# A change to a kernel

A Trainium2 kernel in Tile. Each change is traced through the code before it is run; then its result is given, and at the end why.

## The inputs

From the reference program:

~~~python
kernel_name = 'mk_adj_preln_d2_adj_512_76e627'
~~~

The reference program's inputs, by name, type and shape:

~~~text
x: float32 [4096, 512]
adj: float32 [4096, 4096]
L0_gnn_W: float32 [512, 512]
L1_gnn_weight: float32 [512, 512]
L1_gnn_bias: float32 [512]
L1_gnn_node_w: float32 [512, 1]
L1_gnn_edge_w: float32 [512, 512]
~~~

## The kernel

This version passes the check below. Parts that the changes do not touch are left out, as marked.

~~~python
from contextlib import ExitStack
import concourse.bass as bass
import concourse.tile as tile
from concourse import bass_isa, mybir
from concourse._compat import with_exitstack
from concourse.masks import make_identity
F32 = mybir.dt.float32
BF16 = mybir.dt.bfloat16
U32 = mybir.dt.uint32
I32 = mybir.dt.int32
AF = mybir.ActivationFunctionType
ALU = mybir.AluOpType
AX = mybir.AxisListType
PSUM = bass.MemoryType.PSUM
DRAM = bass.MemoryType.DRAM
P = 128
EPS = 1e-10
CLIP = 1.0 - 1e-7
LN_EPS = 1e-5
NEG_BIG = -9000000000000000.0
GROUPS = [0, 14, 11, 10, 9, 8, 8, 8, 7, 7] + [6] * 8 + [5] * 11 + [4] * 3
SHARED = [0, 4, 3] + [2] * 6 + [1] * 23
LANE_CAPS = (120, 64, 56, 48)
Z_MIN, Z_MAX = 1e-20, 1e30
E_MAX = 80.0
TINY = 1e-30
ATANH_CLIP = 8.317766166719343
class RowMath:
    def __init__(self, nc, pool):
        self.nc, self.pool = nc, pool
    def tile(self, tag, T):
        W = T if T < 4 else -(-T // 8) * 8
        return self.pool.tile([P, W], F32, tag=f"{tag}{W}", name=tag)[:, :T]
    def sqrt(self, v, T):
        nc = self.nc
        s = self.tile("sq_s", T)
        nc.scalar.activation(s, v, AF.Sqrt)
        r = self.tile("sq_r", T)
        nc.vector.reciprocal(r, s)
        q = self.tile("sq_q", T)
        nc.vector.scalar_tensor_tensor(q, v, 0.5, r, ALU.mult, ALU.mult)
        o = self.tile("sq_o", T)
        nc.vector.scalar_tensor_tensor(o, s, 0.5, q, ALU.mult, ALU.add)
        return o
    def norm(self, sumsq, T):
        m = self.tile("nm", T)
        self.nc.vector.tensor_scalar(m, sumsq, EPS * EPS, None, ALU.max)
        return self.sqrt(m, T)
    def artanh_clipped(self, n, T):
        nc = self.nc
        z = self.tile("at_z", T)
        nc.vector.tensor_scalar(z, n, CLIP, None, ALU.min)
        d = self.tile("at_d", T)
        nc.vector.tensor_scalar(d, z, -1.0, 1.0, ALU.mult, ALU.add)
        nc.vector.reciprocal(d, d)
        q = self.tile("at_q", T)
        nc.vector.scalar_tensor_tensor(q, z, 1.0, d, ALU.add, ALU.mult)
        ln = self.tile("at_ln", T)
        nc.scalar.activation(ln, q, AF.Ln)
        big = self.tile("at_big", T)
        nc.vector.tensor_scalar(big, ln, 0.5, None, ALU.mult)
        z2 = self.tile("at_z2", T)
        nc.vector.tensor_mul(z2, z, z)
        p = self.tile("at_p", T)
        nc.vector.tensor_scalar(p, z2, 1.0 / 13.0, None, ALU.mult)
        for k in (11, 9, 7, 5, 3):
            pn = self.tile("at_p", T)
            nc.vector.scalar_tensor_tensor(pn, p, 1.0 / k, z2, ALU.add, ALU.mult)
            p = pn
        o = self.tile("at_o", T)
        nc.vector.scalar_tensor_tensor(o, p, 1.0, z, ALU.add, ALU.mult)
        large = self.tile("at_l", T)
# ... lines 73 to 75 left out
    def tanh(self, v, T):
        o = self.tile("th", T)
        self.nc.scalar.activation(o, v, AF.Tanh)
        return o
    def mul(self, a, b, T, tag="ml"):
        o = self.tile(tag, T)
        self.nc.vector.tensor_mul(o, a, b)
        return o
    def recip(self, a, T, tag="rc"):
        o = self.tile(tag, T)
        self.nc.vector.reciprocal(o, a)
        return o
# ... lines 88 to 100 left out
):
    nc = tc.nc
    N, D = x.shape
    NT = N // P
    DC = D // P
    T4 = 4
    NG = NT // T4
    T2 = 2
    JB = 4
    CB = 512
    NCB = N // CB
    KC = CB // P
    AB = 1024
    LAG = 2
    const = ctx.enter_context(tc.tile_pool(name="const", bufs=1))
    res = ctx.enter_context(tc.tile_pool(name="res", bufs=1))
    wstack = ctx.enter_context(ExitStack())
    wpool = wstack.enter_context(tc.tile_pool(name="wpool", bufs=1, side="right"))
    small = ctx.enter_context(tc.tile_pool(name="small", bufs=4))
    psum = ctx.enter_context(tc.tile_pool(name="psum", bufs=1, space=PSUM))
    dram = ctx.enter_context(tc.tile_pool(name="dram", bufs=1, space=DRAM))
    def bank(tag, bufs):
        return psum.tile([P, CB], F32, tag=tag, name=tag, bufs=bufs)
# ... lines 124 to 127 left out
    def load_weight(tag, w):
        t = wpool.tile([P, DC, D], F32, tag=tag, name=tag)
        nc.sync.dma_start(t, w.rearrange("(c p) f -> p c f", p=P))
        return t
    ident = const.tile([P, P], F32, tag="ident", name="ident")
# ... lines 133 to 135 left out
    for g in range(NG):
        xt = res.tile([P, T4, D], F32, tag=f"x{g}", name=f"x{g}")
        nc.sync.dma_start(xt, x[g * T4 * P : (g + 1) * T4 * P, :].rearrange("(t p) d -> p t d", p=P))
        x_sb.append(xt)
    def layernorm(pool, xs, T, bufs):
        st = small.tile([P, T, nc.vector.BN_STATS_DIM], F32, tag=f"st{T}", name="st")
        mv = small.tile([P, T, nc.vector.BN_AGGR_DIM], F32, tag=f"mv{T}", name="mv")
# ... lines 143 to 148 left out
        z = pool.tile([P, T, D], F32, tag="z", name="z", bufs=bufs)
# ... lines 150 to 154 left out
    def relu_transposed(pool, z, T):
        hT = pool.tile([P, DC, T * P], F32, tag="hT", name="hT", bufs=2)
        for c in range(DC):
            tp = bank("tp", 2)
            for t in range(T):
                nc.tensor.transpose(tp[:, t * P : (t + 1) * P], z[:, t, c * P : (c + 1) * P], ident)
            nc.scalar.activation(hT[:, c, :], tp[:, : T * P], AF.Relu)
        return hT
    x1_dram = []
    with tc.tile_pool(name="ab", bufs=1) as ab:
        Y = [ab.tile([P, T2, D], F32, tag=f"Y{g}", name=f"Y{g}") for g in range(NT // T2)]
        G = [ab.tile([P, T2, 2], F32, tag=f"G{g}", name=f"G{g}") for g in range(NT // T2)]
        for g in range(NT // T2):
# ... lines 168 to 171 left out
            for t in range(T2):
                junk = ab.tile([P, D], F32, tag="junk", name="junk", bufs=2)
# ... lines 174 to 178 left out
            for t in range(T2):
# ... lines 180 to 185 left out
                junk = ab.tile([P, D], F32, tag="junk", name="junk", bufs=2)
# ... lines 187 to 199 left out
            for t in range(T2):
                nc.vector.tensor_scalar(Y[g][:, t, :], Y[g][:, t, :], s[:, t : t + 1], None, ALU.mult)
                junk = ab.tile([P, D], F32, tag="junk", name="junk", bufs=2)
# ... lines 203 to 213 left out
        for g in range(NT // T2):
# ... lines 215 to 217 left out
            for b in range(NT // JB):
                at_sb = ab.tile([P, JB, T2 * P], F32, tag="adjT", name="adjT", bufs=6)
# ... lines 220 to 230 left out
            da = small.tile([P, T2, 2], F32, tag="da", name="da")
# ... lines 232 to 242 left out
            tm = ab.tile([P, T2, D], F32, tag="tm", name="tm", bufs=2)
            sq = row_scalars("sq", T2)
            for t in range(T2):
                nc.scalar.activation(tm[:, t, :], nom[t], AF.Copy, scale=rd[:, t : t + 1])
                junk = ab.tile([P, D], F32, tag="junk", name="junk", bufs=2)
# ... lines 248 to 264 left out
            for t in range(T2):
                nc.scalar.activation(tm[:, t, :], tm[:, t, :], AF.Relu, scale=lc[:, t : t + 1])
                junk = ab.tile([P, D], F32, tag="junk", name="junk", bufs=2)
# ... lines 268 to 277 left out
            xd = dram.tile([P, T2, D], F32, tag=f"x1_{g}", name=f"x1_{g}")
            nc.gpsimd.dma_start(xd, xs)
            x1_dram.append(xd)
    cd = ctx.enter_context(tc.tile_pool(name="cd", bufs=1))
    hhT = [cd.tile([P, DC, T4 * P], F32, tag=f"hhT{g}", name=f"hhT{g}") for g in range(NG)]
    natt = cd.tile([P, NT], F32, tag="natt", name="natt")
    adj_sb = {}
    def load_adj(r):
        adj_sb[r] = []
        for b in range(N // AB):
            a = cd.tile([P, AB], F32, tag="adj", name="adj", bufs=6)
            nc.sync.dma_start(a, adj[r * P : (r + 1) * P, b * AB : (b + 1) * AB])
            adj_sb[r].append(a)
    with tc.tile_pool(name="c", bufs=1) as cp:
        nw = cp.tile([P, D], F32, tag="nw", name="nw")
        nc.sync.dma_start(nw, node_w.rearrange("d one -> (d one)").partition_broadcast(P))
        logit = cp.tile([P, NT], F32, tag="logit", name="logit")
        load_adj(0)
        for g in range(NG):
            z = layernorm(cp, x_sb[g], T4, 1)
            for t in range(T4):
                junk = cp.tile([P, D], F32, tag="junk", name="junk", bufs=2)
# ... lines 300 to 325 left out
        nexp = cp.tile([P, NT], F32, tag="nexp", name="nexp")
# ... lines 327 to 332 left out
    dp = ctx.enter_context(tc.tile_pool(name="d", bufs=1))
    bias_sb = dp.tile([P, D], F32, tag="bias", name="bias")
    nc.sync.dma_start(bias_sb, bias.partition_broadcast(P))
    e_sb, neg_max, zsum, acc, x1 = {}, {}, {}, {}, {}
    def adj_cols(r, k):
        o = k * CB
        return adj_sb[r][o // AB][:, o % AB : o % AB + CB]
    def scores(r, k):
        if k == 0:
            e_sb[r] = []
            neg_max[r] = small.tile([P, NCB], F32, tag="cmax", name="cmax")
# ... lines 344 to 352 left out
        mask = dp.tile([P, CB], F32, tag="mask", name="mask", bufs=2)
        nc.vector.tensor_scalar(mask, adj_cols(r, k), 0.0, NEG_BIG, ALU.is_le, ALU.mult)
        e = dp.tile([P, CB], F32, tag="e", name="e", bufs=NCB + LAG + 2)
# ... lines 356 to 358 left out
    def softmax(r):
        nm = row_scalars("rmax", 1)
        nc.vector.tensor_reduce(nm, neg_max.pop(r), AX.X, ALU.max, negate=True)
        zsum[r] = small.tile([P, NCB], F32, tag="zsum", name="zsum")
        for k in range(NCB):
            e = e_sb[r][k]
            nc.scalar.activation(e, e, AF.Exp, bias=nm, accum_out=zsum[r][:, k : k + 1])
            nc.vector.tensor_mul(e, e, adj_cols(r, k))
    def attend(r, k):
        if k == 0:
            acc[r] = bank("sm", 2)
            x1[r] = dp.tile([P, D], F32, tag="x1", name="x1", bufs=2)
# ... lines 371 to 375 left out
        wT = dp.tile([P, CB], F32, tag="wT", name="wT", bufs=3)
# ... lines 377 to 386 left out
    def finish(r):
        zt = row_scalars("zt", 1)
        nc.vector.tensor_reduce(zt, zsum.pop(r), AX.X, ALU.add)
        co = mul(recip(zt, 1), natt[:, r : r + 1], 1, "co")
        o = dp.tile([P, D], F32, tag="o", name="o", bufs=2)
        nc.vector.scalar_tensor_tensor(o, acc.pop(r), co, x1.pop(r), ALU.mult, ALU.add)
        nc.gpsimd.dma_start(out[r * P : (r + 1) * P, :], o)
        e_sb.pop(r)
        adj_sb.pop(r)
# ... lines 396 to 421 left out
):
    nc = tc.nc
    N, D = x.shape
    NT = N // P
    DC = D // P
    T4 = 4
    T8 = 8
    NK = NT // T8
    CB = 512
    YD = D + 2
    YH = YD // 2
    HD = D + 1
    G, GM = GROUPS, SHARED
    NS = [G[t] - GM[t] for t in range(NT)]
    L1 = P // T8
    L2 = 4
    RUN = 4
    LW = N // L1
    OFF = RUN * L1
    BASE = N + T8 * OFF
    MARK = float(1 << 20)
    const = ctx.enter_context(tc.tile_pool(name="const", bufs=1))
    res = ctx.enter_context(tc.tile_pool(name="res", bufs=1))
    small = ctx.enter_context(tc.tile_pool(name="small", bufs=4))
    psum = ctx.enter_context(tc.tile_pool(name="psum", bufs=1, space=PSUM))
    dram = ctx.enter_context(tc.tile_pool(name="dram", bufs=1, space=DRAM))
    def bank(tag):
        return psum.tile([P, CB], F32, tag=tag, name=tag, bufs={"mm": 3, "acc": 4, "occ": 1}[tag])
# ... lines 450 to 452 left out
    def rsqrt(v, T, plus=0.0, low=None):
# ... lines 454 to 458 left out
        half = rm.pool.tile([P, W16], U32, tag="rs_h", name="rs_h")[:, :T]
        nc.vector.tensor_scalar(half, w.bitcast(U32), 1, None, ALU.logical_shift_right)
        guess = rm.pool.tile([P, W16], U32, tag="rs_g", name="rs_g")[:, :T]
        nc.vector.tensor_scalar(guess, half, -1.0, float(0x5F3759DF), ALU.mult, ALU.add)
        y = guess.bitcast(F32)
        for _ in range(3):
# ... lines 465 to 471 left out
    def norm(sumsq, T):
        r, w = rsqrt(sumsq, T, low=EPS * EPS)
        return mul(w, r, T, "nm"), r
    ident = const.tile([P, P], F32, tag="ident", name="ident")
    make_identity(nc, ident)
    off_diag = const.tile([P, P], BF16, tag="off_diag", name="off_diag")
    nc.vector.tensor_scalar(off_diag, ident, -1.0, 1.0, ALU.mult, ALU.add)
    ones = const.tile([P, 1], F32, tag="ones", name="ones")
    nc.vector.memset(ones, 1.0)
    code_col = const.tile([P, 1], F32, tag="code_col", name="code_col")
    nc.gpsimd.iota(code_col, [[0, 1]], base=P, channel_multiplier=1, allow_small_or_imprecise_dtypes=True)
    code = const.tile([P, 2 * P - 1], BF16, tag="code", name="code")
    nc.vector.memset(code, 0.0)
    nc.vector.tensor_copy(code[:, P - 1 : P], code_col)
    rows_of = const.tile([P, P], F32, tag="rows_of", name="rows_of")
    nc.gpsimd.iota(rows_of, [[1, P]], base=0, channel_multiplier=0, allow_small_or_imprecise_dtypes=True)
    rev = const.tile([P, LW], F32, tag="rev", name="rev")
# ... lines 489 to 495 left out
    K2 = P // L2
    share = const.tile([P, K2], F32, tag="share", name="share")
    nc.vector.tensor_reduce(share, ident.rearrange("p (m k) -> p k m", k=K2), AX.X, ALU.add)
    ones4 = const.tile([T4, P], F32, tag="ones4", name="ones4")
    nc.vector.memset(ones4, 1.0)
    tile_ids = const.tile([T4, T4, P], F32, tag="tile_ids", name="tile_ids")
# ... lines 502 to 504 left out
    of_tile = const.tile([T4, T4, P], F32, tag="of_tile", name="of_tile")
    nc.vector.tensor_scalar(of_tile, tile_ids, 0.0, None, ALU.is_equal)
    over = const.tile([P, 3 * NK + 1], F32, tag="over", name="over")
    nc.vector.memset(over, 0.0)
    good = const.tile([P, NT], F32, tag="good", name="good")
    diag = const.tile([P, NT], F32, tag="diag", name="diag")
    nc.gpsimd.memset(diag[:, 0:1], 0.0)
    neg_e = const.tile([P, NT], F32, tag="neg_e", name="neg_e")
    logit = const.tile([P, NT], F32, tag="logit", name="logit")
    natt = const.tile([P, NT], F32, tag="natt", name="natt")
    z_hub = const.tile([P, NT], F32, tag="z_hub", name="z_hub")
# ... lines 516 to 518 left out
    NG = g_off[NT]
    tile_of = const.tile([P, NG], F32, tag="tile_of", name="tile_of")
    limit = const.tile([P, NG], F32, tag="limit", name="limit")
# ... lines 522 to 525 left out
    row_0 = const.tile([P, NG], F32, tag="row_0", name="row_0")
    nc.vector.tensor_scalar(row_0, tile_of, float(P), None, ALU.mult)
    idx = const.tile([P, NG], U32, tag="idx", name="idx")
    idx_row = const.tile([P, NG], U32, tag="idx_row", name="idx_row")
    row_f = const.tile([P, NG], F32, tag="row_f", name="row_f")
    idx_v = const.tile([P, NG], U32, tag="idx_v", name="idx_v")
    idx_b = const.tile([P, NG], U32, tag="idx_b", name="idx_b")
    own_row = const.tile([P, NG], F32, tag="own_row", name="own_row")
    vals = const.tile([P, NG], F32, tag="vals", name="vals")
    nc.vector.memset(vals, 0.0)
    vpos = const.tile([P, NG], F32, tag="vpos", name="vpos")
    vrec = const.tile([P, NG], F32, tag="vrec", name="vrec")
    blocks = res.tile([P, m_off[NT], P], F32, tag="blocks", name="blocks")
    nc.gpsimd.memset(blocks, 0.0)
    hub = res.tile([P, N], F32, tag="hub", name="hub")
    y0 = res.tile([P, YD], F32, tag="y0", name="y0")
    s0 = res.tile([P, YD], F32, tag="s0", name="s0")
    u0 = res.tile([P, D], F32, tag="u0", name="u0")
    nc.gpsimd.memset(u0, 0.0)
    z0 = res.tile([P, CB], F32, tag="z0", name="z0")
    nc.gpsimd.memset(z0, 0.0)
    gT0 = res.tile([P, DC, P], F32, tag="gT0", name="gT0")
    y_dram = dram.tile([N, YD], F32, tag="y", name="y")
    h_dram = dram.tile([N, HD], F32, tag="h", name="h")
    g_dram = dram.tile([N, HD], F32, tag="g", name="g")
    x1_dram = dram.tile([N, D], F32, tag="x1", name="x1")
    def quad_rows(a, q):
        return a[q * T4 * P : (q + 1) * T4 * P, :].rearrange("(t p) d -> p t d", p=P)
    def tile_rows(a, t):
        return a[t * P : (t + 1) * P, :]
    halves = (slice(0, YH), slice(YH, YD))
    def layernorm_relu(xs, T):
        st = small.tile([P, T4, nc.vector.BN_STATS_DIM], F32, tag="st", name="st")
        mv = small.tile([P, T4, nc.vector.BN_AGGR_DIM], F32, tag="mv", name="mv")
        for t in range(T):
            nc.vector.bn_stats(st[:, t, :], xs[:, t, :D])
            nc.vector.bn_aggr(mv[:, t, :], st[:, t, :])
        rstd, _ = rsqrt(mv[:, :T, 1], T, plus=LN_EPS)
        shift = row_scalars("shift", T)
        nc.vector.scalar_tensor_tensor(shift, mv[:, :T, 0], -1.0, rstd, ALU.mult, ALU.mult)
        for t in range(T):
            nc.scalar.activation(
                xs[:, t, :D], xs[:, t, :D], AF.Relu, bias=shift[:, t : t + 1], scale=rstd[:, t : t + 1]
            )
    def transposed(hT, z, T):
        for c in range(DC):
            tp = bank("mm")
            for t in range(T):
                nc.tensor.transpose(tp[:, t * P : (t + 1) * P], z[:, t, c * P : (c + 1) * P], ident)
            nc.scalar.copy(hT[:, c, : T * P], tp[:, : T * P])
    def chunks_transposed(dst, rows):
        tp = bank("mm")
        for c in range(DC):
            nc.tensor.transpose(tp[:, c * P : (c + 1) * P], rows[:, c * P : (c + 1) * P], ident)
        nc.scalar.copy(dst.rearrange("p c r -> p (c r)"), tp)
    def gather(dst, table, index, last):
        nc.gpsimd.indirect_dma_start(
            out=dst,
            out_offset=None,
            in_=table,
            in_offset=bass.IndirectOffsetOnAxis(ap=index, axis=0),
            bounds_check=last,
            oob_is_err=False,
        )
# ... lines 590 to 593 left out
    def next_row(kind, ring):
        used[kind] += 1
        return ring[(used[kind] - 1) % len(ring)]
    s_stack, a_stack = ExitStack(), ExitStack()
    s_pool = s_stack.enter_context(tc.tile_pool(name="s", bufs=1, side="right"))
    a_pool = a_stack.enter_context(tc.tile_pool(name="a", bufs=1))
    ML = T8 * L2
    spread = s_pool.tile([ML, ML, K2], F32, tag="spread", name="spread")
# ... lines 602 to 604 left out
    masks = [s_pool.tile([P, L1, LW // RUN, RUN], BF16, tag=f"mask{i}", name="mask") for i in range(2)]
# ... lines 606 to 609 left out
    def scan(t):
        tt, b = t % T8, t // T8
        if b not in occ_of:
            occ_of[b] = bank("occ")
            scan.first = t
        occ = occ_of[b]
        last = tt == 0 or t == 1
        m = masks[t % 2]
        for part in range(4):
            c0, c1 = max(part * N // 4, P), (part + 1) * N // 4
            a = s_pool.tile([P, N // 4], F32, tag="adj", name="adj", bufs=3)[:, : c1 - c0]
            nc.sync.dma_start(a, adj[t * P : (t + 1) * P, c0:c1])
            nc.vector.tensor_scalar(
                m[:, :, c0 // OFF : c1 // OFF, :],
                a.rearrange("p (k l c) -> p l k c", l=L1, c=RUN),
                0.0,
                None,
                ALU.not_equal,
            )
            if c0 <= t * P < c1:
                o = t * P - c0
                junk = s_pool.tile([P, P], F32, tag="junk_s", name="junk", bufs=1)
                nc.vector.scalar_tensor_tensor(
                    junk, a[:, o : o + P], 1.0, ident, ALU.mult, ALU.mult, accum_out=diag[:, t : t + 1]
                )
                mv = m[:, :, t * kk : (t + 1) * kk, :]
                nc.vector.tensor_mul(mv, mv, off_diag.rearrange("p (k l c) -> p l k c", l=L1, c=RUN))
        for ln in range(L1):
            r = tt * L1 + ln
            nc.tensor.matmul(
                occ[:, :LW],
                code[:, P - 1 - r : 2 * P - 1 - r],
                m[:, ln, :, :].rearrange("p k c -> p (k c)"),
                start=(t == scan.first and ln == 0),
                stop=(last and ln == L1 - 1),
                skip_group_check=True,
            )
    def top_rounds(lst, key, n, over_col):
        for r in range(n // 8):
            top = lst[:, r * 8 : (r + 1) * 8]
            nc.vector.max(out=top, in_=key)
            nc.vector.match_replace(out=key, in_to_replace=top, in_values=key, imm_value=0.0)
        rows, cols = key.shape
        junk = s_pool.tile([P, CB], F32, tag="junk_l", name="junk", bufs=1)[:rows, :cols]
        nc.vector.scalar_tensor_tensor(
            junk, key, 0.0, key, ALU.is_gt, ALU.bypass, accum_out=over[:rows, over_col : over_col + 1]
        )
    def lists(b):
        tiles = [t for t in range(b * T8, b * T8 + T8) if t]
        v = occ_of[b][:, :LW]
        k1 = s_pool.tile([P, LW], F32, tag="k1", name="k1", bufs=1)
        nc.vector.scalar_tensor_tensor(k1, v, 0.0, rev, ALU.is_gt, ALU.mult)
        mark = s_pool.tile([P, CB], F32, tag="junk_l", name="mark", bufs=1)[:, :LW]
        nc.vector.tensor_scalar(mark, v, 2.0 * P, MARK, ALU.is_ge, ALU.mult)
        r = s_pool.tile([P, CB], F32, tag="lst2", name="r", bufs=1)[:, :LW]
        nc.vector.tensor_scalar(r, v, -float(P), 0.0, ALU.add, ALU.max)
        nc.vector.scalar_tensor_tensor(k1, r, float(P - 1), k1, ALU.min, ALU.add)
        nc.vector.tensor_add(k1, k1, mark)
        cap = LANE_CAPS[b]
        lst = s_pool.tile([P, P], F32, tag="lst", name="lst", bufs=1)[:, :cap]
        top_rounds(lst, k1, cap, 3 * b)
        q, rows, K = L1 // L2, ML, K2
        ps = bank("mm")
        for i in range(q):
            nc.tensor.matmul(
                ps[:rows, i * cap : (i + 1) * cap], ident[:, i:P:q], lst, start=True, stop=True
            )
        key = s_pool.tile([P, CB], F32, tag="key2", name="key2", bufs=1)[:rows, : q * cap]
        nc.scalar.copy(key, ps[:rows, : q * cap])
        top = max(G[t] for t in tiles) * K
        lst2 = s_pool.tile([P, CB], F32, tag="lst2", name="lst2", bufs=1)[:rows, :top]
        top_rounds(lst2, key, top, 3 * b + 1)
        GB = max(g_off[T8 * (i + 1)] - g_off[T8 * i] for i in range(NK))
        gs = slice(g_off[tiles[0]], g_off[tiles[-1] + 1])
        nb = gs.stop - gs.start
        kt = s_pool.tile([P, GB], F32, tag="kt", name="kt", bufs=1)[:, :nb]
        left = list(tiles)
        while left:
            some, n = [], 0
            while left and n + G[left[0]] * K <= CB:
                some.append(left.pop(0))
                n += G[some[-1]] * K
            ps = bank("mm")
# ... lines 693 to 704 left out
            sh = s_pool.tile([P, CB], F32, tag="sh", name="sh", bufs=1)[:, :n].rearrange(
# ... lines 706 to 714 left out
        junk = s_pool.tile([P, GB], F32, tag="junk_k", name="junk", bufs=1)[:, :nb]
# ... lines 716 to 718 left out
        ku = s_pool.tile([P, GB], U32, tag="ku", name="ku", bufs=1)[:, :nb]
        nc.vector.tensor_copy(ku, kt)
        cu = s_pool.tile([P, GB], U32, tag="cu", name="cu", bufs=1)[:, :nb]
        nc.vector.tensor_scalar(cu, ku, 7, (1 << 13) - 1, ALU.logical_shift_right, ALU.bitwise_and)
        ru = s_pool.tile([P, GB], U32, tag="ru", name="ru", bufs=1)[:, :nb]
        nc.vector.tensor_scalar(ru, ku, P - 1, None, ALU.bitwise_and)
        nc.vector.tensor_copy(row_f[:, gs], ru)
        top_of = s_pool.tile([P, GB], F32, tag="top_of", name="top_of", bufs=1)[:, :nb]
# ... lines 727 to 733 left out
        nc.vector.tensor_sub(own_row[:, gs], idx[:, gs], row_0[:, gs])
    def fetch(b):
        for t in range(max(b * T8, 1), b * T8 + T8):
            for g in range(G[t]):
                j = g_off[t] + g
                if g < GM[t]:
                    blk = blocks[:, m_off[t] + g, :]
                    gather(blk, adj_t_rows, idx_b[:, j : j + 1], last_piece)
                    nc.vector.scalar_tensor_tensor(
                        blk, rows_of, own_row[:, j : j + 1], blk, ALU.not_equal, ALU.mult
                    )
                else:
                    gather(vals[:, j : j + 1], adj_t_vals, idx_v[:, j : j + 1], last_entry)
    def one_hot(pool, t, g, weight):
        oh = pool.tile([P, P], F32, tag="oh", name="oh", bufs=6)
        j = g_off[t] + g
        nc.vector.tensor_scalar(oh, rows_of, row_f[:, j : j + 1], weight, ALU.is_equal, ALU.mult)
        return oh
    w0_sb = a_pool.tile([P, DC, D], F32, tag="w0", name="w0")
    nc.sync.dma_start(w0_sb, w0.rearrange("(c p) f -> p c f", p=P))
    def first_tile_block(pool, tiles):
        n = len(tiles)
        a0 = pool.tile([P, T4, P], F32, tag="a0", name="a0", bufs=2)[:, :n, :]
        nc.sync.dma_start(
            a0, adj_t[tiles[0] * P : (tiles[-1] + 1) * P, 0:P].rearrange("(t p) i -> p t i", p=P)
        )
        return a0
    ys, sums_of = {}, {}
    def hidden_rows(q):
        k, i = q // 2, q % 2
        if i == 0:
            ys[k] = a_pool.tile([P, T8, YD], F32, tag="y", name="y", bufs=2)
            nc.gpsimd.memset(ys[k][:, :, D + 1 : YD], 1.0)
            sums_of[k] = row_scalars("sums", 2 * T8)
        y, sums = ys[k], sums_of[k]
        xs = a_pool.tile([P, T4, D], F32, tag="x", name="x", bufs=2)
        nc.sync.dma_start(xs, quad_rows(x, q))
        layernorm_relu(xs, T4)
        hT = a_pool.tile([P, DC, T4 * P], F32, tag="hT", name="hT", bufs=1)
        transposed(hT, xs, T4)
        for t in range(T4):
            r = i * T4 + t
            junk = a_pool.tile([P, D], F32, tag="junk", name="junk", bufs=2)
            nc.vector.scalar_tensor_tensor(
                junk, xs[:, t, :], 1.0, xs[:, t, :], ALU.mult, ALU.mult, accum_out=sums[:, r : r + 1]
            )
            ps = bank("acc")
            for c in range(DC):
                nc.tensor.matmul(
                    ps, hT[:, c, t * P : (t + 1) * P], w0_sb[:, c, :], start=(c == 0), stop=(c == DC - 1)
                )
            nc.scalar.copy(y[:, r, :D], ps)
            junk = a_pool.tile([P, D], F32, tag="junk", name="junk", bufs=2)
            nc.scalar.activation(junk, ps, AF.Square, accum_out=sums[:, T8 + r : T8 + r + 1])
    def midpoint_inputs(k):
        y, sums = ys[k], sums_of[k]
        both, rec = norm(sums, 2 * T8)
        xn, mn, mss = both[:, :T8], both[:, T8:], sums[:, T8:]
        at = artanh_clipped(xn, T8)
        arg = mul(mul(mn, rec[:, :T8], T8), at, T8, "arg")
        s = mul(tanh(arg, T8), rec[:, T8:], T8, "s")
        sl = row_scalars("sl", T8)
        nc.vector.scalar_tensor_tensor(sl, mss, EPS * EPS, s, ALU.is_gt, ALU.mult)
        gam = mul(mul(mss, sl, T8), sl, T8, "Xss")
        nc.vector.tensor_scalar(gam, gam, -1.0, 1.0, ALU.mult, ALU.add)
        nc.vector.reciprocal(gam, gam)
        gm = row_scalars("gm", T8)
        nc.vector.tensor_scalar(gm, gam, 2.0, 1e-15, ALU.mult, ALU.max)
        nc.vector.tensor_scalar(y[:, :, D], gm, -1.0, None, ALU.add)
        sg = mul(sl, gm, T8, "sg")
        for t in range(T8):
            nc.scalar.activation(y[:, t, :D], y[:, t, :D], AF.Copy, scale=sg[:, t : t + 1])
        nc.sync.dma_start(
            y_dram[k * T8 * P : (k + 1) * T8 * P, :].rearrange("(t p) d -> p t d", p=P), y
        )
        if k == 0:
            nc.scalar.copy(y0, y[:, 0, :])
        a0 = [first_tile_block(a_pool, range(4 * q, 4 * q + 4)) for q in (2 * k, 2 * k + 1)]
        for hf in halves:
            ps = bank("acc")
            for t in range(T8):
                nc.tensor.matmul(
                    ps[:, :YH], a0[t // T4][:, t % T4, :], y[:, t, hf], start=(t == 0), stop=(t == T8 - 1)
                )
            if k == 0:
                nc.scalar.copy(s0[:, hf], ps[:, :YH])
            else:
                nc.vector.tensor_add(s0[:, hf], s0[:, hf], ps[:, :YH])
    order = [t for k in reversed(range(NK)) for t in reversed(range(k * T8, k * T8 + T8)) if t]
    scans = iter(order)
    def scan_some(n):
        for _ in range(n):
            scan(next(scans))
    for q in range(NT // T4):
        hidden_rows(q)
        scan_some(2)
        if q % 2:
            midpoint_inputs(q // 2)
        if q == 4:
            lists(NK - 1)
            fetch(NK - 1)
        if q == 5:
            for i in range(4):
                nc.sync.dma_start(
                    hub[:, i * N // 4 : (i + 1) * N // 4], adj_t[0:P, i * N // 4 : (i + 1) * N // 4]
                )
    a_stack.close()
    b_stack = ExitStack()
    bp = b_stack.enter_context(tc.tile_pool(name="b", bufs=1))
    bias_sb = bp.tile([P, D], F32, tag="bias", name="bias")
    nc.sync.dma_start(bias_sb, bias.partition_broadcast(P))
    nw = bp.tile([P, D], F32, tag="nw", name="nw")
    nc.sync.dma_start(nw, node_w.rearrange("d one -> (d one)").partition_broadcast(P))
    rows_y = [bp.tile([P, YD], F32, tag=f"yg{i}", name="yg") for i in range(8)]
    for r in rows_y:
        nc.gpsimd.memset(r, 0.0)
    def midpoint_sums(t, dst):
        own = bp.tile([P, YD], F32, tag="row", name="yown", bufs=4)
        nc.sync.dma_start(own, tile_rows(y_dram, t))
        banks = [bank("acc") for _ in halves]
        for hf, ps in zip(halves, banks):
            nc.tensor.matmul(ps[:, :YH], hub[:, t * P : (t + 1) * P], y0[:, hf], start=True, stop=False)
        for g in range(G[t]):
            j = g_off[t] + g
            yg = next_row("y", rows_y)
            gather(yg, y_dram[:, :], idx[:, j : j + 1], last_row)
            w = blocks[:, m_off[t] + g, :] if g < GM[t] else one_hot(bp, t, g, vals[:, j : j + 1])
            for hf, ps in zip(halves, banks):
                nc.tensor.matmul(ps[:, :YH], w, yg[:, hf], start=False, stop=(g == G[t] - 1))
        for hf, ps in zip(halves, banks):
            nc.vector.scalar_tensor_tensor(
                dst[:, hf], own[:, hf], diag[:, t : t + 1], ps[:, :YH], ALU.mult, ALU.add
            )
    def midpoint(parts):
        tm = [part[:, i, :] for part in parts for i in range(part.shape[1])]
        T = len(tm)
        pair = row_scalars("ends", 2 * T)
        den_in, alpha = pair[:, :T], pair[:, T:]
        o = 0
        for part in parts:
            n = part.shape[1]
            nc.vector.tensor_copy(den_in[:, o : o + n], part[:, :, D])
            nc.vector.tensor_copy(alpha[:, o : o + n], part[:, :, D + 1])
            o += n
        raw = row_scalars("raw", T)
        for t in range(T):
            junk = bp.tile([P, D], F32, tag="junk", name="junk", bufs=2)
            nc.scalar.activation(junk, tm[t][:, :D], AF.Square, accum_out=raw[:, t : t + 1])
        sgn = row_scalars("sgn", T)
        nc.vector.tensor_scalar(sgn, den_in, 0.0, 2.0, ALU.is_ge, ALU.mult)
        den = row_scalars("den", T)
        nc.vector.tensor_scalar(den, den_in, -1.0, EPS, ALU.mult, ALU.max)
        nc.vector.tensor_max(den, den, den_in)
        den2 = row_scalars("den2", T)
        nc.vector.scalar_tensor_tensor(den2, sgn, -1.0, den, ALU.add, ALU.mult)
        rd = recip(den2, T, "rd")
        pair = row_scalars("pair", 2 * T)
        sq, om = pair[:, :T], pair[:, T:]
        nc.vector.tensor_mul(sq, mul(raw, rd, T), rd)
        nc.vector.tensor_scalar(om, sq, -1.0, 1.0, ALU.mult, ALU.add)
        nc.vector.tensor_scalar(om, om, EPS, None, ALU.max)
        root, _ = norm(pair, 2 * T)
        ra = row_scalars("ra", T)
        nc.vector.tensor_scalar(ra, root[:, T:], 1.0, None, ALU.add)
        nc.vector.reciprocal(ra, ra)
        an = row_scalars("an", T)
        nc.vector.tensor_mul(an, root[:, :T], ra)
        nc.vector.tensor_scalar(an, an, EPS, None, ALU.max)
        v = mul(artanh_clipped(an, T), alpha, T, "v")
        nc.vector.tensor_scalar(v, v, ATANH_CLIP, -ATANH_CLIP, ALU.min, ALU.max)
        ls = mul(mul(mul(v, ra, T), recip(an, T), T), rd, T, "ls")
        us = row_scalars("us", T)
        for t in range(T):
            nc.scalar.activation(tm[t][:, :D], tm[t][:, :D], AF.Relu, scale=ls[:, t : t + 1])
            junk = bp.tile([P, D], F32, tag="junk", name="junk", bufs=2)
            nc.scalar.activation(junk, tm[t][:, :D], AF.Square, accum_out=us[:, t : t + 1])
        un, ru = norm(us, T)
        return mul(tanh(un, T), ru, T, "f")
    edge_sb = bp.tile([P, T4, YD], F32, tag="tm", name="edge", bufs=3)
    nc.sync.dma_start(edge_sb[:, :, :D], edge_w.rearrange("(c p) f -> p c f", p=P))
    edgeT = bp.tile([P, DC, T4 * P], F32, tag="hT", name="edgeT", bufs=1)
    transposed(edgeT, edge_sb, DC)
    m_sb = bp.tile([P, DC, D], F32, tag="m", name="m")
# ... lines 917 to 923 left out
    def attention_inputs(tiles, xs, scale):
        T, t0 = len(tiles), tiles[0]
        rows = slice(t0 * P, (t0 + T) * P)
        for t in range(T):
            r = t0 + t
            xr = bp.tile([P, D], F32, tag="xr", name="xr", bufs=2)
            nc.sync.dma_start(xr, tile_rows(x, r))
            nc.vector.scalar_tensor_tensor(
                xs[:, t, :D], xs[:, t, :D], scale[:, t : t + 1], xr, ALU.mult, ALU.add
            )
            xb = bp.tile([P, YD], F32, tag="row", name="xb", bufs=4)[:, :D]
            nc.vector.tensor_add(xb, xs[:, t, :D], bias_sb)
            nc.sync.dma_start(tile_rows(x1_dram, r), xb)
        nc.gpsimd.memset(xs[:, :, D : D + 1], 1.0)
        h = xs
        layernorm_relu(h, T)
        nc.sync.dma_start(h_dram[rows, :].rearrange("(t p) d -> p t d", p=P), h[:, :, :HD])
        hT = bp.tile([P, DC, T4 * P], F32, tag="hT", name="hT", bufs=1)
        transposed(hT, h, T)
        for t in range(T):
            r = t0 + t
            junk = bp.tile([P, D], F32, tag="junk", name="junk", bufs=2)
# ... lines 946 to 953 left out
            gt = bp.tile([P, YD], F32, tag="row", name="gt", bufs=4)[:, :HD]
            nc.scalar.copy(gt[:, :D], ps)
            junk = bp.tile([P, D], F32, tag="junk", name="junk", bufs=2)
# ... lines 957 to 959 left out
            nc.vector.tensor_copy(neg_e[:, r : r + 1], gt[:, D:HD])
            nc.sync.dma_start(tile_rows(g_dram, r), gt)
            if r == 0:
                chunks_transposed(gT0, gt)
        n = T * P
        a0 = first_tile_block(bp, tiles).rearrange("p t i -> p (t i)")
        ps = bank("acc")
        hub_too = t0 > 0
# ... lines 968 to 972 left out
        p = bp.tile([P, CB], F32, tag="junk", name="p0", bufs=2)
# ... lines 974 to 977 left out
        m = bp.tile([P, CB], F32, tag="junk", name="m0", bufs=2)
        nc.vector.scalar_tensor_tensor(m[:, :n], a0, 0.0, tp[:, :n], ALU.is_gt, ALU.mult)
        nc.vector.tensor_add(z0[:, :n], z0[:, :n], m[:, :n])
        w = bp.tile([P, CB], F32, tag="junk", name="w0_", bufs=2)
# ... lines 982 to 988 left out
        if not hub_too:
            return
        nT = bank("mm")
        nc.tensor.transpose(nT[:T, :P], neg_e[:, t0 : t0 + T], ident)
        by_row = bp.tile([P, CB], F32, tag="junk", name="by_row", bufs=2).rearrange("p (t i) -> p t i", i=P)
# ... lines 994 to 1001 left out
        p = bp.tile([P, CB], F32, tag="junk", name="ph", bufs=2)
        nc.scalar.activation(p[:, :n], ps[:, :n], AF.Exp)
        m = bp.tile([P, CB], F32, tag="junk", name="mh", bufs=2)
        hub_rows = hub[:, rows]
        nc.vector.scalar_tensor_tensor(m[:, :n], hub_rows, 0.0, p[:, :n], ALU.is_gt, ALU.mult)
        nc.vector.tensor_mul(hub_rows, m[:, :n], hub_rows)
# ... lines 1008 to 1012 left out
        nc.vector.tensor_copy(z_hub[:, t0 : t0 + T], zp[:, :T])
    tm0 = s0.rearrange("p (t d) -> p t d", t=1)
    attention_inputs([0], tm0, midpoint([tm0]))
    parts_of, scales = {}, {}
    def step_sums(k):
        parts_of[k] = []
        for q in (2 * k, 2 * k + 1):
            tiles = [t for t in range(q * T4, q * T4 + T4) if t]
            tm = bp.tile([P, T4, YD], F32, tag="tm", name="tm", bufs=3)[:, : len(tiles), :]
            for i, t in enumerate(tiles):
                midpoint_sums(t, tm[:, i, :])
            parts_of[k].append((tiles, tm))
    def step_chain(k):
        scales[k] = midpoint([tm for _, tm in parts_of[k]])
    def step_inputs(k):
        o = 0
        for tiles, tm in parts_of[k]:
            n = len(tiles)
            attention_inputs(tiles, tm, scales[k][:, o : o + n])
            o += n
    lists(2)
    fetch(2)
    scan_some(4)
    step_sums(3)
    scan_some(4)
    step_chain(3)
    lists(1)
    fetch(1)
    step_inputs(3)
    scan_some(4)
    step_sums(2)
    scan_some(3)
    lists(0)
    step_chain(2)
    step_inputs(2)
    step_sums(1)
    fetch(0)
    s_stack.close()
    step_chain(1)
    step_inputs(1)
    step_sums(0)
    step_chain(0)
    step_inputs(0)
# ... lines 1056 to 1058 left out
    tiny = bp.tile([P, NG], F32, tag="tiny", name="tiny")
    nc.vector.tensor_scalar(tiny, vpos, TINY, None, ALU.is_ge)
    nc.vector.scalar_tensor_tensor(
        tiny, vpos, 0.0, tiny, ALU.is_gt, ALU.subtract, accum_out=over[:, 3 * NK : 3 * NK + 1]
    )
    nc.vector.scalar_tensor_tensor(z_hub, diag, 0.0, z_hub, ALU.is_gt, ALU.add)
# ... lines 1065 to 1077 left out
    dp = ctx.enter_context(tc.tile_pool(name="d", bufs=1))
    weight_sb = dp.tile([P, DC, D], F32, tag="weight", name="weight")
    nc.sync.dma_start(weight_sb, weight.rearrange("(c p) f -> p c f", p=P))
    rows_h = [dp.tile([P, YD], F32, tag=f"hg{i}", name="hg") for i in range(23)]
    rows_g = [dp.tile([P, HD], F32, tag=f"gg{i}", name="gg") for i in range(11)]
# ... lines 1083 to 1086 left out
    def load(t):
        x1 = dp.tile([P, D], F32, tag="x1", name="x1", bufs=3)
# ... lines 1089 to 1092 left out
        g_own = dp.tile([P, HD], F32, tag="g_own", name="g_own", bufs=2)
        nc.sync.dma_start(g_own, tile_rows(g_dram, t))
        h_own = dp.tile([P, HD], F32, tag="h_own", name="h_own", bufs=3)
# ... lines 1096 to 1104 left out
    def transpose_shared(t):
        if t == 0:
            return
        gTs[t] = dp.tile([P, DC, P], F32, tag="gT", name="gT", bufs=2)
        chunks_transposed(gTs[t], own_rows[t][1])
        hTs[t] = []
        for g in range(GM[t]):
            hT = dp.tile([P, DC, P], F32, tag="hgT", name="hgT", bufs=3)
            chunks_transposed(hT, hg[t][g])
            hTs[t].append(hT)
            if g > 1:
                score_shared(t, g - 2)
    def score_shared(t, g):
        ps = bank("mm")
        for c in range(DC):
            nc.tensor.matmul(
                ps[:, :P], gTs[t][:, c, :], hTs[t][g][:, c, :], start=(c == 0), stop=(c == DC - 1)
            )
        p = dp.tile([P, P], F32, tag="p", name="p", bufs=5)
        nc.scalar.activation(p, ps[:, :P], AF.Exp, bias=neg_e[:, t : t + 1])
        ps_of[t, g] = p
    def scores_shared(t):
        for g in range(max(GM[t] - 2, 0), GM[t]):
            score_shared(t, g)
    def weights_shared(t):
# ... lines 1130 to 1132 left out
        m = dp.tile([P, max(GM), P], F32, tag="m", name="m", bufs=2)[:, :gm, :]
        w = dp.tile([P, max(GM), P], F32, tag="w", name="w", bufs=2)[:, :gm, :]
# ... lines 1135 to 1140 left out
        if gm > 1:
            zc = dp.tile([P, P], F32, tag="zc", name="zc", bufs=2)
# ... lines 1143 to 1146 left out
    def weights_single(t):
# ... lines 1148 to 1150 left out
        e = dp.tile([P, max(NS)], F32, tag="e", name="e", bufs=3)[:, :ns]
        for s in range(ns):
            rows = hg[t][gm + s]
            junk = dp.tile([P, HD], F32, tag="junk", name="junk", bufs=1)
# ... lines 1155 to 1166 left out
    def sums(t):
        z = row_scalars("z", 1)
        if t == 0:
            zcol = dp.tile([P, P], F32, tag="zc", name="zc", bufs=2)
# ... lines 1171 to 1175 left out
        else:
# ... lines 1177 to 1202 left out
            u = dp.tile([P, D], F32, tag="u", name="u", bufs=2)
# ... lines 1204 to 1216 left out
    def transpose_sums(t):
        uTs[t] = dp.tile([P, DC, P], F32, tag="uT", name="uT", bufs=2)
        chunks_transposed(uTs[t], us[t][0])
    def finish_rows(t):
        ps = bank("mm")
        for c in range(DC):
            nc.tensor.matmul(ps, uTs[t][:, c, :], weight_sb[:, c, :], start=(c == 0), stop=(c == DC - 1))
        o = own_rows[t][0]
        nc.vector.scalar_tensor_tensor(o, ps, us[t][1], o, ALU.mult, ALU.add)
        nc.sync.dma_start(tile_rows(out, t), o)
    NH, NGG = len(rows_h), len(rows_g)
# ... lines 1228 to 1236 left out
        before = seq[n - 1] if n else None
        after = seq[n + 1] if 1 <= n < NT - 1 else None
# ... lines 1239 to 1273 left out
def adj_preln_kernel(ctx: ExitStack, tc: tile.TileContext, *args: bass.AP):
    nc = tc.nc
    flag = ctx.enter_context(tc.tile_pool(name="flag", bufs=1))
    fails = flag.tile([1, 1], I32, tag="fails", name="fails")
    listed_path(tc, fails, *args)
    n = nc.values_load(fails[0:1, 0:1], min_val=0, max_val=1)
    with tc.If(n > 0):
        dense_path(tc, *args)
_OUT = ((4096, 512), "float32")
def kernel(x, adj, L0_gnn_W, L1_gnn_weight, L1_gnn_bias, L1_gnn_node_w, L1_gnn_edge_w):
# ... lines 1284 to 1299 left out
    for name, a in ins.items():
        a = _np.ascontiguousarray(a)
        arrays[f"in_{name}_dram"] = a
        args.append(nc.dram_tensor(f"in_{name}_dram", a.shape, mybir.dt.from_np(a.dtype), kind="ExternalInput").ap())
    shape, dtype = _OUT
    args.append(nc.dram_tensor("out_dram", shape, mybir.dt.from_np(_np.dtype(dtype)), kind="ExternalOutput").ap())
# ... lines 1306 to 1310 left out
~~~

## The check

Each version is built for the chip and then run in the instruction-level simulator with its race detector on. The run must end, and the outputs must be finite and agree with the reference within bounds. A version can fail by a data race, a semaphore race, a deadlock, NaN or inf, wrong values, a read of memory that it has not written, or a refusal by the build. The simulator fills memory that was never written with NaN and refuses most reads of bytes that still belong to an earlier tile. Tile gives a tile its slot at its first write; tiles of one tag take their slots in the order in which the code first writes them, while other ready work may be reordered; a deadlock over slots is found when the kernel is built.

## Change 1, to the kernel above

~~~diff
--- before.py
+++ after.py
@@ -644,11 +644,25 @@
                 stop=(last and ln == L1 - 1),
                 skip_group_check=True,
             )
+    def weave(main, n, *others):
+        done = [0] * len(others)
+        for i, _ in enumerate(main):
+            for o, (it, m) in enumerate(others):
+                while done[o] * n < (i + 1) * m:
+                    done[o] += 1
+                    next(it, None)
+        for it, _ in others:
+            for _ in it:
+                pass
+    def lists_of(b):
+        tiles = [t for t in range(b * T8, b * T8 + T8) if t]
+        return lists(b), LANE_CAPS[b] // 8 + max(G[t] for t in tiles) * K2 // 8 + 4
     def top_rounds(lst, key, n, over_col):
         for r in range(n // 8):
             top = lst[:, r * 8 : (r + 1) * 8]
             nc.vector.max(out=top, in_=key)
             nc.vector.match_replace(out=key, in_to_replace=top, in_values=key, imm_value=0.0)
+            yield
         rows, cols = key.shape
         junk = s_pool.tile([P, CB], F32, tag="junk_l", name="junk", bufs=1)[:rows, :cols]
         nc.vector.scalar_tensor_tensor(
@@ -667,7 +681,7 @@
         nc.vector.tensor_add(k1, k1, mark)
         cap = LANE_CAPS[b]
         lst = s_pool.tile([P, P], F32, tag="lst", name="lst", bufs=1)[:, :cap]
-        top_rounds(lst, k1, cap, 3 * b)
+        yield from top_rounds(lst, k1, cap, 3 * b)
         q, rows, K = L1 // L2, ML, K2
         ps = bank("mm")
         for i in range(q):
@@ -678,7 +692,7 @@
         nc.scalar.copy(key, ps[:rows, : q * cap])
         top = max(G[t] for t in tiles) * K
         lst2 = s_pool.tile([P, CB], F32, tag="lst2", name="lst2", bufs=1)[:rows, :top]
-        top_rounds(lst2, key, top, 3 * b + 1)
+        yield from top_rounds(lst2, key, top, 3 * b + 1)
         GB = max(g_off[T8 * (i + 1)] - g_off[T8 * i] for i in range(NK))
         gs = slice(g_off[tiles[0]], g_off[tiles[-1] + 1])
         nb = gs.stop - gs.start
@@ -712,6 +726,7 @@
             )
             o = g_off[some[0]] - gs.start
             nc.vector.tensor_reduce(kt[:, o : o + n // K], sh, AX.X, ALU.add)
+            yield
         junk = s_pool.tile([P, GB], F32, tag="junk_k", name="junk", bufs=1)[:, :nb]
         nc.vector.scalar_tensor_tensor(
             junk, kt, 1.0, limit[:, gs], ALU.mult, ALU.is_ge, accum_out=over[:, 3 * b + 2 : 3 * b + 3]
@@ -785,6 +800,7 @@
             nc.scalar.copy(y[:, r, :D], ps)
             junk = a_pool.tile([P, D], F32, tag="junk", name="junk", bufs=2)
             nc.scalar.activation(junk, ps, AF.Square, accum_out=sums[:, T8 + r : T8 + r + 1])
+            yield
     def midpoint_inputs(k):
         y, sums = ys[k], sums_of[k]
         both, rec = norm(sums, 2 * T8)
@@ -820,23 +836,23 @@
             else:
                 nc.vector.tensor_add(s0[:, hf], s0[:, hf], ps[:, :YH])
     order = [t for k in reversed(range(NK)) for t in reversed(range(k * T8, k * T8 + T8)) if t]
-    scans = iter(order)
-    def scan_some(n):
-        for _ in range(n):
-            scan(next(scans))
-    for q in range(NT // T4):
-        hidden_rows(q)
-        scan_some(2)
-        if q % 2:
-            midpoint_inputs(q // 2)
-        if q == 4:
-            lists(NK - 1)
-            fetch(NK - 1)
-        if q == 5:
-            for i in range(4):
-                nc.sync.dma_start(
-                    hub[:, i * N // 4 : (i + 1) * N // 4], adj_t[0:P, i * N // 4 : (i + 1) * N // 4]
-                )
+    def scan_all(tiles):
+        for t in tiles:
+            scan(t)
+            yield
+    def all_hidden_rows(quads):
+        for q in quads:
+            yield from hidden_rows(q)
+            if q % 2:
+                midpoint_inputs(q // 2)
+    weave(all_hidden_rows(range(4)), 16, (scan_all(order[:8]), 8))
+    weave(all_hidden_rows(range(4, 6)), 8, (scan_all(order[8:12]), 4), lists_of(3))
+    fetch(3)
+    for i in range(4):
+        nc.sync.dma_start(
+            hub[:, i * N // 4 : (i + 1) * N // 4], adj_t[0:P, i * N // 4 : (i + 1) * N // 4]
+        )
+    weave(all_hidden_rows(range(6, 8)), 8, (scan_all(order[12:16]), 4))
     a_stack.close()
     b_stack = ExitStack()
     bp = b_stack.enter_context(tc.tile_pool(name="b", bufs=1))
@@ -860,6 +876,7 @@
             w = blocks[:, m_off[t] + g, :] if g < GM[t] else one_hot(bp, t, g, vals[:, j : j + 1])
             for hf, ps in zip(halves, banks):
                 nc.tensor.matmul(ps[:, :YH], w, yg[:, hf], start=False, stop=(g == G[t] - 1))
+            yield
         for hf, ps in zip(halves, banks):
             nc.vector.scalar_tensor_tensor(
                 dst[:, hf], own[:, hf], diag[:, t : t + 1], ps[:, :YH], ALU.mult, ALU.add
@@ -938,6 +955,7 @@
         h = xs
         layernorm_relu(h, T)
         nc.sync.dma_start(h_dram[rows, :].rearrange("(t p) d -> p t d", p=P), h[:, :, :HD])
+        yield
         hT = bp.tile([P, DC, T4 * P], F32, tag="hT", name="hT", bufs=1)
         transposed(hT, h, T)
         for t in range(T):
@@ -961,6 +979,7 @@
             nc.sync.dma_start(tile_rows(g_dram, r), gt)
             if r == 0:
                 chunks_transposed(gT0, gt)
+            yield
         n = T * P
         a0 = first_tile_block(bp, tiles).rearrange("p t i -> p (t i)")
         ps = bank("acc")
@@ -986,6 +1005,7 @@
                 acc, w[:, t * P : (t + 1) * P], h[:, t, :D], start=(t == 0), stop=(t == T - 1)
             )
         nc.vector.tensor_add(u0, u0, acc)
+        yield
         if not hub_too:
             return
         nT = bank("mm")
@@ -1012,47 +1032,50 @@
             )
         nc.vector.tensor_copy(z_hub[:, t0 : t0 + T], zp[:, :T])
     tm0 = s0.rearrange("p (t d) -> p t d", t=1)
-    attention_inputs([0], tm0, midpoint([tm0]))
-    parts_of, scales = {}, {}
-    def step_sums(k):
-        parts_of[k] = []
-        for q in (2 * k, 2 * k + 1):
-            tiles = [t for t in range(q * T4, q * T4 + T4) if t]
-            tm = bp.tile([P, T4, YD], F32, tag="tm", name="tm", bufs=3)[:, : len(tiles), :]
-            for i, t in enumerate(tiles):
-                midpoint_sums(t, tm[:, i, :])
-            parts_of[k].append((tiles, tm))
-    def step_chain(k):
-        scales[k] = midpoint([tm for _, tm in parts_of[k]])
-    def step_inputs(k):
-        o = 0
-        for tiles, tm in parts_of[k]:
-            n = len(tiles)
-            attention_inputs(tiles, tm, scales[k][:, o : o + n])
-            o += n
-    lists(2)
+    for _ in attention_inputs([0], tm0, midpoint([tm0])):
+        pass
+    parts_of, scales = {k: [] for k in range(NK)}, {}
+    def quad_sums(q):
+        tiles = [t for t in range(q * T4, q * T4 + T4) if t]
+        tm = bp.tile([P, T4, YD], F32, tag="tm", name="tm", bufs=3)[:, : len(tiles), :]
+        parts_of[q // 2].append((tiles, tm))
+        for i, t in enumerate(tiles):
+            yield from midpoint_sums(t, tm[:, i, :])
+    def quad_groups(q):
+        return sum(G[q * T4 : q * T4 + T4])
+    def quad_inputs(q):
+        k, i = q // 2, q % 2
+        if i == 0:
+            scales[k] = midpoint([tm for _, tm in parts_of[k]])
+            yield
+        tiles, tm = parts_of[k][i]
+        o = len(parts_of[k][0][0]) if i else 0
+        yield from attention_inputs(tiles, tm, scales[k][:, o : o + len(tiles)])
+    PIECES = 8
+    def some_of(it, n):
+        for _ in range(n):
+            next(it, None)
+            yield
+    scan_1, scan_0 = scan_all(order[16:24]), scan_all(order[24:])
+    it2, n2 = lists_of(2)
+    weave(some_of(scan_1, 4), 4, (it2, n2))
     fetch(2)
-    scan_some(4)
-    step_sums(3)
-    scan_some(4)
-    step_chain(3)
-    lists(1)
+    for i in range(2):
+        weave(quad_sums(6 + i), quad_groups(6 + i), (some_of(scan_1, 2), 2))
+    it1, n1 = lists_of(1)
+    weave(quad_sums(4), quad_groups(4), (quad_inputs(6), PIECES), (some_of(it1, n1), n1))
+    weave(quad_sums(5), quad_groups(5), (quad_inputs(7), PIECES), (scan_0, 7))
     fetch(1)
-    step_inputs(3)
-    scan_some(4)
-    step_sums(2)
-    scan_some(3)
-    lists(0)
-    step_chain(2)
-    step_inputs(2)
-    step_sums(1)
+    it0, n0 = lists_of(0)
+    weave(quad_sums(2), quad_groups(2), (quad_inputs(4), PIECES), (some_of(it0, n0 // 2), n0 // 2))
+    weave(quad_sums(3), quad_groups(3), (quad_inputs(5), PIECES), (it0, n0 - n0 // 2))
     fetch(0)
     s_stack.close()
-    step_chain(1)
-    step_inputs(1)
-    step_sums(0)
-    step_chain(0)
-    step_inputs(0)
+    for i in range(2):
+        weave(quad_sums(i), quad_groups(i), (quad_inputs(2 + i), PIECES))
+    for i in range(2):
+        for _ in quad_inputs(i):
+            pass
     nc.vector.tensor_scalar(vpos, vals, 0.0, None, ALU.max)
     nc.vector.tensor_scalar(vrec, vals, TINY, None, ALU.max)
     nc.vector.reciprocal(vrec, vrec)
~~~

### Trace

1. The hunks, in the diff's order.
 - `weave` and `lists_of`: Python drivers only.
 - `top_rounds`: one `yield` per round; `lists` delegates with `yield from` twice and yields once per pass of `while left`. Tags: `k1`, `lst`, `key2`, `lst2`, `junk_l`, `kt`; bank `mm`.
 - `hidden_rows`: a `yield` per tile.
 - The first phase: `scan_some` becomes `scan_all`, woven with hidden rows and lists; bank `occ` (1 buffer).
 - `midpoint_sums`: a `yield` per group, while `own` (tag `row`, 4) and two `acc` banks (of 4) are held.
 - `attention_inputs`: three yield places; tags `hT`, `row`, `junk`.
 - The second phase: `quad_sums`, `quad_inputs`, `some_of` and a new order of lists, fetch and sums; tag `tm` (3).

2. `weave`. Per main item, each other advances `while done[o] * n < (i + 1) * m`; at the last item (i + 1 = n), `done` reaches m. Then each other is drained with `for _ in it: pass`. A generator passed directly is therefore always finished, even if its m is too small. A generator wrapped in `some_of(it, k)` has its inner iterator advanced exactly k times, and draining the wrapper adds none.

3. The `occ` bank, one buffer. In the second `weave`, at i = 0, 0*8 < 1*4 holds, so `scan(23)` runs before `lists(3)` takes its first step. Does `occ_of[2]` then wait for ever on `occ_of[3]`? Its first write needs the reads `v = occ_of[b][:, :LW]` in `lists(3)`, which come later in code. Those reads are vector work that depends on the matmuls of scans 31 to 24 only, not on `scan(23)`, and other ready work may be reordered ahead. No cycle. The same shape recurs with `scan(15)` before `lists(2)`, and it closes in the same way. `scan(7)`, the first of `scan_0`, comes after `lists(1)` has issued its three reads of `v`.

4. `tm`, three slots. `edge_sb` comes first, then quads 6, 7 and 4. Quad 5 needs a slot while 6, 7 and 4 hold theirs; `quad_inputs(6)` was drained by the preceding `weave`, so 6 is free. Quad 2 takes 7's slot after `quad_inputs(7)` is drained. Quad 3 takes 4's, 0 takes 5's, 1 takes 2's. The midpoint for k reads both quads of k, and both were complete one `weave` earlier. This closes.

5. `row` and `acc`. `own` is held over the groups of one tile; `quad_inputs` meanwhile writes up to four `xb` in one piece, each freed by its own DMA to `x1_dram`, so three slots circulate. Two `acc` banks are held by the sums, leaving two for attention. Lines 946 to 953, 968 to 972 and 982 to 988 are left out, so the exact number of banks alive in a piece cannot be read; the printed lines show `ps` and `acc`, two. No fault is visible.

6. Does each `lists(b)` finish before its `fetch(b)`? The number of yields is cap/8 + top/8 + passes of `while left`. The tail after the last yield needs one further `next`. `lists_of` returns `LANE_CAPS[b] // 8 + max(G[t] for t in tiles) * K2 // 8 + 4`, with K2 = 128 // 4 = 32. A pass takes tiles while `n + G[left[0]] * K <= CB`, that is, up to 512 / 32 = 16 groups.
 - b = 3: `it` is handed directly to `weave`, so it is drained.
 - b = 2: `(it2, n2)` is direct, so it is drained.
 - b = 0: half goes through `some_of(it0, n0 // 2)`, then `(it0, n0 - n0 // 2)` is direct, so it is drained.
 - b = 1: `(some_of(it1, n1), n1)` only. No later line names `it1`.

7. The count for b = 1. `GROUPS` at tiles 8 to 15 is 7, 7, 6, 6, 6, 6, 6, 6. Passes: 7+7 = 14, and adding 6 gives 20, above 16, so the pass ends; 6+6 = 12, and adding 6 gives 18; again 6+6; again 6+6. That is four passes. Rounds: 64 / 8 = 8; top = 7 * 32 = 224, so 28. Yields: 8 + 28 + 4 = 40. And n1 = 8 + 28 + 4 = 40. The first `next` reaches yield 1, the fortieth reaches yield 40, directly after the fourth `nc.vector.tensor_reduce(kt[:, o : o + n // K], sh, AX.X, ALU.add)`. The tail needs a forty-first, and `some_of` makes exactly 40 calls. Lines 693 to 704 lie inside the pass and do not change the printed loop condition or the printed yield.
 For comparison, b = 2 has 6+6, 5+5+5, 5+5+5, three passes, so a bound of +4 would have sufficed there.

8. What the tail would have written for b = 1: the `limit` check into `over` column 5, `ku`, `cu`, `ru`, `nc.vector.tensor_copy(row_f[:, gs], ru)`, and `nc.vector.tensor_sub(own_row[:, gs], idx[:, gs], row_0[:, gs])`, the last reading `idx[:, gs]`. Lines 727 to 733, between `top_of` and that subtraction, are left out, but they too are in the tail and are not run. Is there another writer of these columns? The printed `const` allocations of `idx`, `idx_v`, `idx_b`, `row_f` and `own_row` have no memset; only `vals` gets one, `nc.vector.memset(vals, 0.0)`. Other blocks use other `gs` ranges. The columns of tiles 8 to 15 stay unwritten.

9. The first reader. `fetch(1)` follows the quad 5 `weave`. At t = 8, g = 0, `SHARED[8]` is 2, so `gather(blk, adj_t_rows, idx_b[:, j : j + 1], last_piece)` takes its indices from bytes that nothing has written, and the next instruction reads `own_row[:, j : j + 1]`, equally unwritten. This is no matter of scheduling: no instruction that writes them exists in the program.

10. Would the values alone hide it? With `oob_is_err=False` a wild index may be skipped, leaving `blocks` and `vals` at zero, and `over` column 5 stays at its memset zero, so the overflow count for the block would not flag it. If the unwritten read were tolerated, quads 2 and 3 would lose their neighbours and be finite but wrong. The read comes before that.

11. The remaining places. `fetch(2)` precedes quads 4 and 5, `fetch(3)` precedes 6 and 7, `fetch(0)` precedes 0 and 1. `scales[k]` has tag `f8` with four buffers, one per k. `s_stack.close()` comes after the last scan and after `it0` is drained. The suspended `it1` holds no slot beyond its issued accesses, so `it0` can take `kt` and the rest.

12. Weighing. Slots and banks close as far as they are printed. The certain fault is the off-by-one in `some_of(it1, n1)`: 40 steps where 41 are needed, so `fetch(1)` would read index columns that were never written. The forecast is a refused or flagged unwritten read, with wrong values behind it if the read were let through.

Verdict before the run: it reads memory that it has not written, or goes out of bounds (chance of passing: 4 in 100).

### Result

The version read memory that it had not written, or went out of bounds.

~~~text
RuntimeError: Attempt to read data for sbuf tensor idx_b_180 (id: 32) accessed memory that's uninitialized
~~~

## Trying a fix

Step 7 found this fault, and step 9 its first reader: `idx_b_180` is tile `idx_b`, read by `fetch(1)`. The repair must run the tail of `lists(1)` first; handing `it1` to `weave` directly drains it whatever the count, whereas a larger bound would still rest on counting.

~~~diff
--- before.py
+++ after.py
@@ -1064,5 +1064,5 @@
         weave(quad_sums(6 + i), quad_groups(6 + i), (some_of(scan_1, 2), 2))
     it1, n1 = lists_of(1)
-    weave(quad_sums(4), quad_groups(4), (quad_inputs(6), PIECES), (some_of(it1, n1), n1))
+    weave(quad_sums(4), quad_groups(4), (quad_inputs(6), PIECES), (it1, n1))
     weave(quad_sums(5), quad_groups(5), (quad_inputs(7), PIECES), (scan_0, 7))
     fetch(1)
~~~

The drain in `weave` now runs the forty-first step, so `idx_b`, `row_f` and `own_row` are written for tiles 8 to 15 before `fetch(1)`. `scan_1` still gets its 8 steps, and `it0` is already handed over directly for its second half. No allocation is enlarged. The remaining risk is a second fault in the later weaves, which the stopped run did not reach, or in left-out lines; the slot orders read so far close. Chance of passing: 89 in 100.

The patched version passed the check.

The run confirms the patch within the check; the patched version was not run on a chip. It cures the fault: the tail of `lists(1)` is now emitted before `fetch(1)`. The line that writes `idx_b` is not printed; that it lies in the tail, in the left-out lines 727 to 733, is inferred from the error and the pass. The weaving by `n1` stays, and the only new waits are those that the tail's own instructions bring. `lists_of` still returns 40 for b = 1, one short of the 41 steps, so wrapping `it1` in `some_of` again would bring the fault back. No other printed place needs mending.

## Why change 1 failed

The rule comes from the code: a generator's tail runs only when it is advanced past its last yield, and draining a counted wrapper such as `some_of` does not advance what it wraps beyond its count. Before the change `lists(1)` was a plain call that ran to its end before `fetch(1)`.

A chip would be harmed too: the instructions that fill the index columns of tiles 8 to 15 would never be emitted, so gathers would use leftover bytes as indices, with wrong sums likely (not run).

The trace in hindsight. The forecast before the first run was right. Step 7 decided it and step 9 named the first failing read. Recounted, and holding: the three passes for b = 2 in step 7, `SHARED[8]` equal to 2 in step 9, and scans 23, 15 and 7 as first of their blocks in step 3.

The patched version keeps the `occ` order of step 3, the `tm` order of step 4 and the bank use of step 5, and it passed, so those doubts are settled for the check. Step 5 rested partly on left-out lines of `attention_inputs`, and the buffer count in step 11 on the left-out lines that bind `mul` and its pool. The case in step 10, an unwritten read let through, was not run.

To carry over. When a function becomes a generator driven by a fixed number of `next` calls, count its yields for each block and, where work follows the last yield, require one call more, unless some line drains that generator itself, or a `yield from` wrapper around it, and not only a counted wrapper such as `some_of`. `scan_all` has no work after its last yield, so the 8 calls for the 8 tiles of `scan_1` are enough.
